# Split the DMA work over two issuing engines: P-transposes alone in a flat loop on sync, x loads and output stores on scalar

A Trainium2 kernel in raw Bass, reviewed for correctness before it was run.

## The reference

~~~python
import numpy as np
import jax
import jax.numpy as jnp
def _softmax(x, axis=-1):
    return jax.nn.softmax(x, axis=axis)
def _gelu(x):
    return jax.nn.gelu(x, approximate=True)
def _silu(x):
    return jax.nn.silu(x)
def _sigmoid(x):
    return jax.nn.sigmoid(x)
def _layernorm(x, axis=-1, eps=1e-5):
    m = jnp.mean(x, axis=axis, keepdims=True)
    v = jnp.var(x, axis=axis, keepdims=True)
    return (x - m) / jnp.sqrt(v + eps)
def _scatter_add(tgt, idx, src, axis=0):
    return tgt.at[idx].add(src)
def _segment_sum(src, seg, n):
    return jax.ops.segment_sum(src, seg, n)
kernel_name = 'mk_adj_resnorm_d1_adj_512_f7b6cd'
def setup_inputs(seed: int = 0):
    np.random.seed(seed)
    _w = jnp.asarray
    def _rec_inputs():
        import jax
        import jax.numpy as jnp
        _gk = jax.random.key(seed)
        x = 7.34e-05 + 1 * jax.random.normal(jax.random.fold_in(_gk, 1), (16, 1024, 512), jnp.float32)
        _a = jax.random.bernoulli(jax.random.fold_in(_gk, 2), 0.03125, (1024, 1024))
        _a = jnp.logical_or(_a, jnp.swapaxes(_a, -1, -2))
        _a = jnp.logical_or(_a, jnp.eye(1024, dtype=bool))
        _af = _a.astype(jnp.float32)
        adj = _af
        return x, adj
    x, adj = _rec_inputs()
    def _L0_gnn_setup():
        import jax, jax.numpy as jnp
        import numpy as np
        B, N, D, H = (16, 1025, 512, 8)
        LN_EPS = 1e-05
        def _make_mask(key, n):
            n_proto = n - 1
            adj = jax.random.bernoulli(key, 0.03, (n_proto, n_proto)).astype(jnp.float32)
            adj = jnp.clip(adj + adj.T + jnp.eye(n_proto, dtype=jnp.float32), 0.0, 1.0)
            mask = jnp.zeros((n, n), dtype=jnp.float32)
            mask = mask.at[0, :].set(1.0).at[:, 0].set(1.0)
            mask = mask.at[1:, 1:].set(adj)
            return mask
        key = jax.random.key(seed)
        ks = jax.random.split(key, 7)
        s = 1.0 / np.sqrt(D)
        return {'x': jax.random.normal(ks[0], (B, N, D), dtype=jnp.float32), 'w_qkv': jax.random.uniform(ks[1], (D, 3 * D), dtype=jnp.float32, minval=-s, maxval=s), 'w_proj': jax.random.uniform(ks[2], (D, D), dtype=jnp.float32, minval=-s, maxval=s), 'b_proj': jnp.zeros((D,), dtype=jnp.float32), 'ln_gamma': jnp.ones((D,), dtype=jnp.float32), 'ln_beta': jnp.zeros((D,), dtype=jnp.float32), 'attn_mask': _make_mask(ks[3], N)}
    _L0_gnn_all = _L0_gnn_setup()
    _L0_gnn_in = {k: v for k, v in _L0_gnn_all.items() if k in ('w_qkv', 'w_proj', 'b_proj', 'ln_gamma', 'ln_beta', )}
    del _L0_gnn_all
    return {
        "x": x,
        "adj": adj,
        "L0_gnn_w_qkv": _L0_gnn_in["w_qkv"],
        "L0_gnn_w_proj": _L0_gnn_in["w_proj"],
        "L0_gnn_b_proj": _L0_gnn_in["b_proj"],
        "L0_gnn_ln_gamma": _L0_gnn_in["ln_gamma"],
        "L0_gnn_ln_beta": _L0_gnn_in["ln_beta"],
    }
def reference(x, adj, L0_gnn_w_qkv, L0_gnn_w_proj, L0_gnn_b_proj, L0_gnn_ln_gamma, L0_gnn_ln_beta):
    import jax
    import jax.numpy as jnp
    def _L0_gnn_ref(x, w_qkv, w_proj, b_proj, ln_gamma, ln_beta, attn_mask):
        import jax, jax.numpy as jnp
        import numpy as np
        B, N, D, H = (16, 1025, 512, 8)
        LN_EPS = 1e-05
        def _make_mask(key, n):
            n_proto = n - 1
            adj = jax.random.bernoulli(key, 0.03, (n_proto, n_proto)).astype(jnp.float32)
            adj = jnp.clip(adj + adj.T + jnp.eye(n_proto, dtype=jnp.float32), 0.0, 1.0)
            mask = jnp.zeros((n, n), dtype=jnp.float32)
            mask = mask.at[0, :].set(1.0).at[:, 0].set(1.0)
            mask = mask.at[1:, 1:].set(adj)
            return mask
        b, n, d = x.shape
        hd = d // H
        scale = hd ** (-0.5)
        qkv = (x @ w_qkv).reshape(b, n, 3, H, hd).transpose(2, 0, 3, 1, 4)
        q, k, v = (qkv[0], qkv[1], qkv[2])
        attn = jnp.einsum('bhnd,bhmd->bhnm', q, k) * scale
        attn = jnp.where(attn_mask[None, None] == 0, -jnp.inf, attn)
        attn = jax.nn.softmax(attn, axis=-1)
        o = jnp.einsum('bhnm,bhmd->bhnd', attn, v).transpose(0, 2, 1, 3).reshape(b, n, d)
        o = o @ w_proj + b_proj
        mu = jnp.mean(o, axis=-1, keepdims=True)
        var = jnp.mean(jnp.square(o - mu), axis=-1, keepdims=True)
        ln = (o - mu) * jax.lax.rsqrt(var + LN_EPS) * ln_gamma + ln_beta
        return o + ln
    x = _layernorm(x + _L0_gnn_ref(x, L0_gnn_w_qkv, L0_gnn_w_proj, L0_gnn_b_proj, L0_gnn_ln_gamma, L0_gnn_ln_beta, adj), axis=-1)
    return x
_drawn_inputs = setup_inputs
def setup_inputs(seed=0):
    import zlib
    import numpy as np
    out = dict(_drawn_inputs(seed))
    spreads = {'L0_gnn_b_proj': (0.0, 0.1), 'L0_gnn_ln_gamma': (1.0, 0.2), 'L0_gnn_ln_beta': (0.0, 0.1)}
    factors = {}
    for name, (base, spread) in spreads.items():
        noise = np.random.default_rng([zlib.crc32(name.encode()), seed]).standard_normal(out[name].shape)
        drawn = base * np.exp(spread * noise) if base else spread * noise
        out[name] = jnp.asarray(drawn.astype(out[name].dtype))
    for name, factor in factors.items():
        out[name] = (out[name] * factor).astype(out[name].dtype)
    return out
~~~

## The kernel before

This version passed the check below.

~~~python
from contextlib import ExitStack
import concourse.bass as bass
from concourse import mybir
F32, F16, BF16 = mybir.dt.float32, mybir.dt.float16, mybir.dt.bfloat16
ALU = mybir.AluOpType
ACT = mybir.ActivationFunctionType
P = 128
B, N, D, H = 16, 1024, 512, 8
HD = D // H
T = N // P
KC = D // P
CH = 512
PAIRS = H // 2
UNITS = PAIRS * T
HEADS = 2 * UNITS
QUARTERS = 4
SLOTS = UNITS * QUARTERS
RING = 4
WSCALE = 256.0
UNSCALE = 1.0 / WSCALE
SCALE = HD ** -0.5
NEG = -1.0e30
EPS = 1e-5
BIAS_LO = 32
NXT, CUR, PRV = "next", "current", "previous"
ORDER = [
    ("QK", 4, CUR), ("QK", 5, CUR), ("QK", 6, CUR), ("OT", 7, PRV), ("PJ", 0, PRV), ("QK", 7, CUR),
    ("PJ", 1, PRV), ("PJ", 2, PRV), ("QK", 8, CUR), ("PJ", 3, PRV), ("QK", 9, CUR), ("OT", 0, CUR),
    ("PJ", 4, PRV), ("QK", 10, CUR), ("PJ", 5, PRV), ("QK", 11, CUR), ("PJ", 6, PRV), ("PJ", 7, PRV),
    ("QK", 12, CUR), ("OT", 1, CUR), ("QK", 13, CUR), ("QK", 14, CUR), ("OT", 2, CUR), ("QK", 15, CUR),
    ("OT", 3, CUR), ("XT", 0, NXT), ("XT", 1, NXT), ("V", 0, NXT), ("V", 1, NXT), ("XT", 2, NXT),
    ("XT", 3, NXT), ("XT", 4, NXT), ("XT", 5, NXT), ("OT", 4, CUR), ("V", 2, NXT), ("XT", 6, NXT),
    ("XT", 7, NXT), ("V", 3, NXT), ("QK", 0, NXT), ("V", 4, NXT), ("QK", 1, NXT), ("OT", 5, CUR),
    ("V", 5, NXT), ("QK", 2, NXT), ("V", 6, NXT), ("QK", 3, NXT), ("OT", 6, CUR), ("V", 7, NXT),
]
MATMULS = {"XT": KC, "OT": T // 2, "QK": 3 * KC, "V": 3 * KC, "PJ": 3 * KC + 1}
COST = {"XT": 5, "OT": 5, "QK": 9, "V": 9, "PJ": 9}
def items_by_slot():
    items = [(t, i) for t in ORDER for i in range(MATMULS[t[0]])]
    total = sum(COST[t[0]] for t, _ in items)
    slots, spent = [[] for _ in range(SLOTS)], 0
    for t, i in items:
        slots[spent * SLOTS // total].append((t, i))
        spent += COST[t[0]]
    return slots
ITEMS = items_by_slot()
END_SLOT = {t: s for s in range(SLOTS) for t, i in ITEMS[s] if i == MATMULS[t[0]] - 1}
PJ_UNIT = [END_SLOT[("PJ", t, PRV)] // QUARTERS for t in range(T)]
def active(b, whose):
    if not isinstance(b, int):
        return True
    return {NXT: -1 <= b < B - 1, CUR: 0 <= b < B, PRV: 1 <= b <= B}[whose]
def turn_numbers(b, vector_only):
    def listed(body):
        return [t for t in ORDER if active(body, t[2]) and not (vector_only and t[0] == "PJ")]
    if isinstance(b, int):
        before = sum(len(listed(x)) for x in range(-1, b))
        return {t: (before, i) for i, t in enumerate(listed(b))}
    full = [t for t in ORDER if not (vector_only and t[0] == "PJ")]
    before = b * len(full) + (len(listed(-1)) + len(listed(0)) - len(full))
    return {t: (before, i) for i, t in enumerate(full)}
def plus(pair, k):
    return pair[0] + (pair[1] + k)
def parity(b, turn):
    before, i = turn_numbers(b if isinstance(b, int) else 1, False)[turn]
    return (before + i) % 2
def slot_items(b, s):
    return [(t, i) for t, i in ITEMS[s] if active(b, t[2])]
def turns_ended(b, s, later):
    found = []
    for t in ORDER:
        at = END_SLOT[t] + later
        body = b - 1 if at >= SLOTS else b
        if at % SLOTS == s and active(body, t[2]):
            found.append((body, t))
    return found
def owner(b, whose):
    return {NXT: b + 1, CUR: b, PRV: b - 1}[whose]
def is_batch(b):
    return not isinstance(b, int) or 0 <= b < B
def unit_before(b, u, back):
    return (b, u - back) if u >= back else (b - 1, u - back + UNITS)
def wait(eng, sem, value):
    if isinstance(value, int) and value <= 0:
        return
    eng.wait_ge(sem, value)
def wait_alone(eng, sem, value):
    if isinstance(value, int) and value <= 0:
        return
    eng.wait_ge(sem, value)
    eng.nop(nofuse=True)
def attention_block(nc, x, adj, w_qkv, w_proj, b_proj, gamma, beta, out):
    x_pairs = x.rearrange("b (t two p) d -> (b t) p two d", two=2, p=P)
    out_pairs = out.rearrange("b (t two p) d -> (b t) p two d", two=2, p=P)
    with ExitStack() as ctx:
        def sb(name, shape, dt):
            return ctx.enter_context(nc.sbuf_tensor(name, shape, dt))
        def sem(name):
            return ctx.enter_context(nc.semaphore(name))
        def sems(name, n):
            return [sem(f"{name}{i}") for i in range(n)]
        mask_q = sb("mask_q", [P, T, N], BF16)
        w_hi = sb("w_hi", [P, KC, 3 * D], F16)
        w_lo = sb("w_lo", [P, KC, 3 * D], F16)
        wp_hi = sb("wp_hi", [P, KC, D], F16)
        wp_lo = sb("wp_lo", [P, KC, D], F16)
        xt_hi = sb("xt_hi", [P, KC, N], F16)
        xt_lo = sb("xt_lo", [P, KC, N], F16)
        x_nat = sb("x_nat", [P, 4, D], F32)
        qk_hi = sb("qk_hi", [P, 2, 2, N], F16)
        qk_lo = sb("qk_lo", [P, 2, 2, N], F16)
        KEYS, QUERIES = 0, 1
        v_both = sb("v_both", [P, 2, T, H, 2 * HD], F16)
        p32 = sb("p32", [P, RING, N], F32)
        p_hi = sb("p_hi", [P, RING, N], F16)
        p_lo = sb("p_lo", [P, RING, N], F16)
        pt_hi = sb("pt_hi", [P, RING, T, P], F16)
        pt_lo = sb("pt_lo", [P, RING, T, P], F16)
        o_pair = sb("o_pair", [P, 2, T, P], F32)
        ot_hi = sb("ot_hi", [P, KC, N], F16)
        ot_lo = sb("ot_lo", [P, KC, N], F16)
        row_min = sb("row_min", [P, RING], F32)
        row_sum = sb("row_sum", [P, 2 * RING], F32)
        recip = sb("recip", [P, 2, 2], F32)
        y = sb("y", [P, 2, D], F32)
        ln_t = sb("ln_t", [P, D], F32)
        stats = sb("stats", [P, 2, 6], F32)
        mv = sb("mv", [P, 2, 3], F32)
        norm = sb("norm", [P, 2], F32)
        minus_half = sb("minus_half", [P, 1], F32)
        gamma_b = sb("gamma_b", [P, D], F32)
        beta_b = sb("beta_b", [P, D], F32)
        ones = sb("ones", [P, P], F16)
        bias_rows = sb("bias_rows", [P, D], F16)
        ident = sb("ident", [P, P], F32)
        staging = v_both[:, :, :, :, :].rearrange("p a t h d -> p (a t h d)").bitcast(F32)
        w_in = staging[:, 0:KC * 3 * D].rearrange("p (k n) -> p k n", k=KC)
        wp_in = ot_lo[:, :, :].rearrange("p k n -> p (k n)").bitcast(F32).rearrange("p (k n) -> p k n", k=KC)
        adj_in = o_pair[:, :, :, :].rearrange("p a t n -> p a (t n)")
        def pb(name, banks):
            return ctx.enter_context(nc.psum_tensor(name, [P, banks * CH], F32))
        scores = [pb("scores_a", 2), pb("scores_b", 2)]
        pv_bank = [pb(f"pv_bank{i}", 1) for i in range(2)]
        side = [pb(f"side{i}", 1) for i in range(2)]
        w_loaded, wp_loaded, const_loaded = sem("w_loaded"), sem("wp_loaded"), sem("const_loaded")
        adj_loaded = sems("adj_loaded", 2)
        ident_zero, ident_ready, half_set = sem("ident_zero"), sem("ident_ready"), sem("half_set")
        bias_ready, bias_zero = sem("bias_ready"), sem("bias_zero")
        w_hi_ready, w_ready, mask_ready = sem("w_hi_ready"), sem("w_ready"), sem("mask_ready")
        x_loaded, stored = sems("x_loaded", 2), sems("stored", 2)
        s_ready, min_done, exp_done = sem("s_ready"), sem("min_done"), sem("exp_done")
        hi_done, lo_done = sem("hi_done"), sem("lo_done")
        hi_turned, lo_turned = sems("hi_turned", RING), sems("lo_turned", RING)
        pv_done, recip_done, o_done = sem("pv_done"), sem("recip_done"), sem("o_done")
        side_ready, side_act, side_dve = sem("side_ready"), sem("side_act"), sem("side_dve")
        xr_biased, sum1_done, sum2_done = sem("xr_biased"), sem("sum1_done"), sem("sum2_done")
        stat_a, stat_b = sem("stat_a"), sem("stat_b")
        sigma_a, sigma_b = sem("sigma_a"), sem("sigma_b")
        scaled_done, out_ready = sem("scaled_done"), sem("out_ready")
        block = ctx.enter_context(nc.Block())
        def bodies(eng, body):
            body(-1, 1)
            body(0, 0)
            with eng.Fori(1, B - 2, 2) as b:
                body(b, 1)
                body(b + 1, 0)
            body(B - 1, 1)
            body(B, 0)
        def first(b):
            return isinstance(b, int) and b < 0
        def head(b, u, ab):
            return b * HEADS + (2 * u + ab)
        def turned(b, u, ab):
            return b * (16 * HEADS // RING) + 16 * ((2 * u + ab) // RING)
        def x_count(b, kind, k):
            if isinstance(b, int) and b <= 0:
                return (b + 1) * 32 + 16 * (k + 1)
            if isinstance(b, int) and b == B:
                return b * 64 - 32 + 16 * (k + 1)
            return b * 64 + ((0 if kind == "LN" else 32) + 16 * (k + 1))
        def tiles_before(b):
            return b * T - T
        @block.sync
        def _(sp):
            def load_for_xt(b, tp):
                if not active(b, NXT):
                    return
                if tp >= 2:
                    wait_alone(sp, side_ready, plus(turn_numbers(b, False)[("XT", 2 * tp - 3, NXT)], 1))
                elif active(b, PRV):
                    wait_alone(sp, stored[tp], b * 32)
                elif b == 0:
                    wait_alone(sp, side_ready, plus(turn_numbers(-1, False)[("XT", 2 * tp + 5, NXT)], 1))
                sp.dma_start(x_nat[:, 2 * (tp % 2):2 * (tp % 2) + 2, :], x_pairs[(b + 1) * (T // 2) + tp, :, :, :]
                             ).then_inc(x_loaded[tp % 2], 16)
            def load_for_ln(b, tp):
                if not active(b, PRV):
                    return
                if tp >= 2:
                    wait_alone(sp, stored[tp % 2], b * 32 - 16)
                elif isinstance(b, int) and b == B:
                    wait_alone(sp, stored[tp], (B - 1) * 32)
                else:
                    wait_alone(sp, side_ready, plus(turn_numbers(b - 1, False)[("XT", 2 * tp + 5, NXT)], 1))
                sp.dma_start(x_nat[:, 2 * (tp % 2):2 * (tp % 2) + 2, :], x_pairs[(b - 1) * (T // 2) + tp, :, :, :]
                             ).then_inc(x_loaded[tp % 2], 16)
            def store(b, tp):
                if not active(b, PRV):
                    return
                wait_alone(sp, out_ready, tiles_before(b) + (2 * tp + 2))
                sp.dma_start(out_pairs[(b - 1) * (T // 2) + tp, :, :, :], x_nat[:, 2 * (tp % 2):2 * (tp % 2) + 2, :]
                             ).then_inc(stored[tp % 2], 16)
            load_for_xt(-1, 0)
            load_for_xt(-1, 1)
            for kc in range(KC):
                sp.dma_start(w_in[:, kc, :], w_qkv[kc * P:(kc + 1) * P, :]).then_inc(w_loaded, 16)
            for t in range(2):
                sp.dma_start(adj_in[:, t, :], adj[t * P:(t + 1) * P, :]).then_inc(adj_loaded[t], 16)
            load_for_xt(-1, 2)
            load_for_xt(-1, 3)
            for kc in range(KC):
                sp.dma_start(wp_in[:, kc, :], w_proj[kc * P:(kc + 1) * P, :]).then_inc(wp_loaded, 16)
            for dst, src in ((gamma_b, gamma), (beta_b, beta)):
                sp.dma_start(dst[:, :], src.rearrange("(o n) -> o n", o=1).broadcast_to([P, D])).then_inc(const_loaded, 16)
            for row in (0, BIAS_LO):
                sp.dma_start(ln_t[row:row + 1, :], b_proj.rearrange("(o n) -> o n", o=1)).then_inc(const_loaded, 16)
            for t in range(2, T):
                sp.wait_ge(mask_ready, t - 1)
                sp.dma_start(adj_in[:, t % 2, :], adj[t * P:(t + 1) * P, :]).then_inc(adj_loaded[t % 2], 16)
            def turn_hi(b, u, ab):
                slot = (2 * u + ab) % RING
                wait_alone(sp, hi_done, head(b, u, ab) + 1)
                wait_alone(sp, pv_done, head(b, u, ab) - (RING - 1))
                sp.dma_start_transpose(pt_hi[:, slot, :, :], p_hi[:, slot, :]).then_inc(hi_turned[slot], 16)
            def turn_lo(b, u, ab):
                slot = (2 * u + ab) % RING
                wait_alone(sp, lo_done, head(b, u, ab) + 1)
                sp.dma_start_transpose(pt_lo[:, slot, :, :], p_lo[:, slot, :]).then_inc(lo_turned[slot], 16)
            def body(b, par):
                for u in range(UNITS):
                    ub, uk = unit_before(b, u, 1)
                    if is_batch(ub):
                        for ab in range(2):
                            turn_hi(ub, uk, ab)
                    for tp in range(T // 2):
                        if u == (0, 1)[tp] if tp < 2 else u == PJ_UNIT[2 * tp - 3] + 4:
                            load_for_ln(b, tp)
                        if u == (PJ_UNIT[2 * tp + 1] + 4):
                            store(b, tp)
                    if is_batch(ub):
                        for ab in range(2):
                            turn_lo(ub, uk, ab)
                    if not first(b):
                        for tp, at in ((0, PJ_UNIT[5] + 5), (1, PJ_UNIT[7] + 4),
                                       (2, END_SLOT[("XT", 1, NXT)] // QUARTERS + 1),
                                       (3, END_SLOT[("XT", 3, NXT)] // QUARTERS + 1)):
                            if u == at:
                                load_for_xt(b, tp)
            bodies(sp, body)
            for i in range(2):
                sp.wait_ge(stored[i], 16 * B * T // 4)
        @block.tensor
        def _(pe):
            pe.wait_ge(ident_ready, 1)
            def side_matmul(b, turn, i):
                kind, idx, whose = turn
                bank = side[parity(b, turn)]
                batch = owner(b, whose)
                if i == 0:
                    number = turn_numbers(b, False)[turn]
                    wait(pe, side_act, plus(number, -1))
                    all_turns = list(turn_numbers(b, False))
                    at = all_turns.index(turn)
                    before = len([t for t in all_turns[:at] if t[0] != "PJ"])
                    behind = 0 if at and all_turns[at - 1][0] == "PJ" else 1
                    base = next(iter(turn_numbers(b, True).values()))[0]
                    wait(pe, side_dve, base + (before - behind))
                k, part = min(i // 3, KC - 1), i % 3
                if kind == "XT":
                    if i == 0 and idx % 2 == 0:
                        pe.wait_ge(x_loaded[idx // 2 % 2], x_count(b, "XT", idx // 4))
                    mm = nc.tensor.transpose(bank[:, i * P:(i + 1) * P], x_nat[:, idx % 4, i * P:(i + 1) * P], ident[:, :])
                elif kind == "OT":
                    pair, half = idx // 2, idx % 2
                    if i == 0:
                        pe.wait_ge(o_done, batch * UNITS + (8 * pair + 4 * half + 4))
                    mm = nc.tensor.transpose(bank[:, i * P:(i + 1) * P], o_pair[:, pair % 2, half * 4 + i, :], ident[:, :])
                elif kind == "QK":
                    if i == 0 and idx == 0:
                        pe.wait_ge(side_dve, plus(turn_numbers(b, True)[("XT", T - 1, NXT)], 1))
                    g = idx % 4
                    col = (idx // 4) * P + (D if g < 2 else 0)
                    w = (w_hi, w_hi, w_lo)[part]
                    xt = (xt_hi, xt_lo, xt_hi)[part]
                    mm = nc.tensor.matmul(bank[:, :], w[:, k, col:col + P], xt[:, k, (g % 2) * CH:(g % 2 + 1) * CH],
                                          start=(i == 0), stop=(i == 3 * KC - 1))
                else:
                    if kind == "V":
                        rows, w, cols = (xt_hi, xt_lo, xt_hi)[part], (w_hi, w_hi, w_lo)[part], slice(2 * D, 3 * D)
                        if i == 0:
                            if first(b) and idx == 0:
                                pe.wait_ge(w_ready, 2 * KC)
                            pe.wait_ge(side_dve, plus(turn_numbers(b, True)[("XT", idx, NXT)], 1))
                    else:
                        rows, w, cols = (ot_hi, ot_lo, ot_hi)[part], (wp_hi, wp_hi, wp_lo)[part], slice(0, D)
                        if i == 0 and idx == 0:
                            pe.wait_ge(side_dve, plus(turn_numbers(b, True)[("OT", 7, PRV)], 1))
                    if i < 3 * KC:
                        mm = nc.tensor.matmul(bank[:, :], rows[:, k, idx * P:(idx + 1) * P], w[:, k, cols],
                                              start=(i == 0), stop=(i == MATMULS[kind] - 1))
                    else:
                        mm = nc.tensor.matmul(bank[:, :], ones[:, :], bias_rows[:, :], start=False, stop=True)
                if i == MATMULS[kind] - 1:
                    mm.then_inc(side_ready, 1)
            def unit_scores(b, u):
                pair, qt = u // T, u % T
                sl = pair % 2
                made_in = b - 1 if pair == 0 else b
                whose = NXT if pair == 0 else CUR
                if qt == 0:
                    wait_alone(pe, side_dve, plus(turn_numbers(made_in, True)[("QK", 4 * pair + 2, whose)], 1))
                if qt == 4:
                    wait_alone(pe, side_dve, plus(turn_numbers(made_in, True)[("QK", 4 * pair + 3, whose)], 1))
                wait_alone(pe, exp_done, head(b, u, 0))
                q = slice(qt * P, (qt + 1) * P)
                for n, (left, right) in enumerate(((qk_hi, qk_hi), (qk_hi, qk_lo), (qk_lo, qk_hi))):
                    for half in range(2):
                        keys = slice(half * CH, (half + 1) * CH)
                        for ab in range(2):
                            rows = slice(ab * HD, (ab + 1) * HD)
                            mm = nc.tensor.matmul(scores[ab][:, keys], left[rows, sl, QUERIES, q],
                                                  right[rows, sl, KEYS, keys], start=(n == 0), stop=(n == 2))
                mm.then_inc(s_ready, 1)
            def times_v(b, par, u, ab):
                ub, uk = unit_before(b, u, 2)
                if not is_batch(ub):
                    return
                vp = par if u >= 2 else 1 - par
                slot = (2 * uk + ab) % RING
                h = 2 * (uk // T) + ab
                bank = pv_bank[uk % 2]
                wait_alone(pe, hi_turned[slot], turned(ub, uk, ab) + 16)
                wait_alone(pe, lo_turned[slot], turned(ub, uk, ab) + 16)
                if ab == 0:
                    wait_alone(pe, o_done, ub * UNITS + (uk - 1))
                    if uk == 0:
                        wait_alone(pe, side_dve, plus(turn_numbers(b - 1, True)[("V", T - 1, NXT)], 1))
                o = bank[:, ab * HD:(ab + 1) * HD]
                for kt in range(T):
                    hi, lo = pt_hi[:, slot, kt, :], pt_lo[:, slot, kt, :]
                    v_hi, v_lo = v_both[:, vp, kt, h, 0:HD], v_both[:, vp, kt, h, HD:2 * HD]
                    nc.tensor.matmul(o, hi, v_hi, start=(kt == 0 and ab == 0), stop=False, skip_group_check=True)
                    nc.tensor.matmul(o, hi, v_lo, start=False, stop=False, skip_group_check=True)
                    mm = nc.tensor.matmul(o, lo, v_hi, start=False, stop=(kt == T - 1), skip_group_check=True)
                mm.then_inc(pv_done, 1)
            def body(b, par):
                if isinstance(b, int) and b == 0:
                    pe.wait_ge(w_ready, 4 * KC)
                    pe.wait_ge(bias_ready, 4)
                for u in range(UNITS):
                    if active(b, CUR):
                        unit_scores(b, u)
                    for j in range(QUARTERS):
                        if j % 2:
                            times_v(b, par, u, j // 2)
                        for turn, i in slot_items(b, u * QUARTERS + j):
                            side_matmul(b, turn, i)
            bodies(pe, body)
        @block.scalar
        def _(act):
            def prepare_weights():
                act.wait_ge(w_loaded, 16 * KC)
                for kc in range(KC):
                    nc.scalar.activation(w_hi[:, kc, :], w_in[:, kc, :], ACT.Copy, scale=WSCALE).then_inc(w_hi_ready, 1)
            def prepare_projection():
                act.wait_ge(wp_loaded, 16 * KC)
                for kc in range(KC):
                    nc.scalar.activation(wp_hi[:, kc, :], wp_in[:, kc, :], ACT.Copy, scale=WSCALE).then_inc(w_hi_ready, 1)
                act.wait_ge(const_loaded, 64)
                act.wait_ge(bias_zero, 1)
                nc.scalar.activation(bias_rows[0:1, :], ln_t[0:1, :], ACT.Copy, scale=WSCALE).then_inc(bias_ready, 1)
                nc.scalar.activation(ot_hi[BIAS_LO:BIAS_LO + 1, 0, 0:D], ln_t[BIAS_LO:BIAS_LO + 1, :], ACT.Copy,
                                     scale=WSCALE).then_inc(bias_ready, 1)
            def side_out(b, par, turn):
                kind, idx, whose = turn
                batch = owner(b, whose)
                bank = side[parity(b, turn)]
                if kind == "QK":
                    pair, part = idx // 4, idx % 4
                    used = batch * UNITS + (T * (pair - 2) + 4 if part == 2 else T * (pair - 1))
                    wait(act, s_ready, used)
                elif kind == "OT" and idx < 2 and active(b, PRV):
                    wait(act, side_ready, plus(turn_numbers(b, False)[("PJ", 4 * idx + 3, PRV)], 1))
                elif kind == "V" and idx == 0:
                    wait(act, pv_done, b * HEADS)
                elif kind == "PJ" and idx >= 2:
                    act.wait_ge(sum1_done, tiles_before(b) + (idx - 1))
                    act.wait_ge(scaled_done, tiles_before(b) + (idx - 1))
                act.wait_ge(side_ready, plus(turn_numbers(b, False)[turn], 1))
                if kind == "XT":
                    nc.scalar.activation(xt_hi[:, :, idx * P:(idx + 1) * P], bank[:, :].rearrange("p (k q) -> p k q", k=KC),
                                         ACT.Copy).then_inc(side_act, 1)
                elif kind == "OT":
                    nc.scalar.activation(ot_hi[:, idx // 2, (idx % 2) * CH:(idx % 2 + 1) * CH], bank[:, :],
                                         ACT.Copy).then_inc(side_act, 1)
                elif kind == "QK":
                    nc.scalar.activation(qk_hi[:, pair % 2, KEYS if part < 2 else QUERIES, (part % 2) * CH:(part % 2 + 1) * CH],
                                         bank[:, :], ACT.Copy, scale=UNSCALE).then_inc(side_act, 1)
                elif kind == "V":
                    nc.scalar.activation(v_both[:, 1 - par, idx, :, 0:HD], bank[:, :].rearrange("p (h d) -> p h d", h=H),
                                         ACT.Copy, scale=UNSCALE).then_inc(side_act, 1)
                else:
                    nc.scalar.activation(y[:, idx % 2, :], bank[:, :], ACT.Copy, scale=UNSCALE).then_inc(side_act, 1)
            def exponential(b, u, ab):
                slot = (2 * u + ab) % RING
                wait(act, lo_done, head(b, u, ab) - (RING - 1))
                act.wait_ge(min_done, head(b, u, ab) + 1)
                nc.scalar.activation(p32[:, slot, :], scores[ab][:, :], ACT.Exp, bias=row_min[:, slot:slot + 1], scale=-1.0,
                                     accum_out=row_sum[:, (2 * u + ab) % (2 * RING):(2 * u + ab) % (2 * RING) + 1]
                                     ).then_inc(exp_done, 1)
            def high_part(b, u, ab):
                ub, uk = unit_before(b, u, 1)
                if not is_batch(ub):
                    return
                slot = (2 * uk + ab) % RING
                wait(act, hi_turned[slot], turned(ub, uk, ab))
                act.wait_ge(exp_done, head(ub, uk, ab) + 1)
                nc.scalar.activation(p_hi[:, slot, :], p32[:, slot, :], ACT.Copy).then_inc(hi_done, 1)
            def body(b, par):
                for u in range(UNITS):
                    for j in range(QUARTERS):
                        s = u * QUARTERS + j
                        if first(b) and s == END_SLOT[("XT", 1, NXT)] + 2:
                            prepare_weights()
                        if first(b) and s == END_SLOT[("V", 3, NXT)] + 2:
                            prepare_projection()
                        if j < 2:
                            high_part(b, u, j)
                        elif active(b, CUR):
                            exponential(b, u, j - 2)
                        for body_of, turn in turns_ended(b, s, 1):
                            side_out(body_of, par if s else 1 - par, turn)
            bodies(act, body)
        @block.vector
        def _(dve):
            nc.vector.memset(bias_rows[:, :], 0.0).then_inc(bias_zero, 1)
            nc.vector.memset(ones[:, :], 1.0).then_inc(bias_ready, 1)
            def prepare_weights():
                for kc in range(KC):
                    dve.wait_ge(w_hi_ready, kc + 1)
                    nc.vector.scalar_tensor_tensor(w_lo[:, kc, :], w_in[:, kc, :], WSCALE, w_hi[:, kc, :],
                                                   ALU.mult, ALU.subtract).then_inc(w_ready, 2)
            def prepare_mask(t):
                dve.wait_ge(adj_loaded[t % 2], 16 * (t // 2 + 1))
                nc.vector.tensor_scalar(mask_q[:, t, :], adj_in[:, t % 2, :], 0.0, NEG, ALU.is_equal, ALU.mult
                                        ).then_inc(mask_ready, 1)
            def prepare_projection():
                for kc in range(KC):
                    dve.wait_ge(w_hi_ready, KC + kc + 1)
                    nc.vector.scalar_tensor_tensor(wp_lo[:, kc, :], wp_in[:, kc, :], WSCALE, wp_hi[:, kc, :],
                                                   ALU.mult, ALU.subtract).then_inc(w_ready, 2)
                dve.wait_ge(bias_ready, 3)
                nc.vector.scalar_tensor_tensor(bias_rows[BIAS_LO:BIAS_LO + 1, :], ln_t[BIAS_LO:BIAS_LO + 1, :],
                                               WSCALE, ot_hi[BIAS_LO:BIAS_LO + 1, 0, 0:D], ALU.mult, ALU.subtract
                                               ).then_inc(bias_ready, 1)
            def side_out(b, par, turn):
                kind, idx, whose = turn
                if kind == "PJ":
                    return
                bank = side[parity(b, turn)]
                dve.wait_ge(side_act, plus(turn_numbers(b, False)[turn], 1))
                if kind == "XT":
                    at = slice(idx * P, (idx + 1) * P)
                    nc.vector.tensor_tensor(xt_lo[:, :, at], bank[:, :].rearrange("p (k q) -> p k q", k=KC),
                                            xt_hi[:, :, at], ALU.subtract).then_inc(side_dve, 1)
                elif kind == "OT":
                    at = slice((idx % 2) * CH, (idx % 2 + 1) * CH)
                    nc.vector.tensor_tensor(ot_lo[:, idx // 2, at], bank[:, :], ot_hi[:, idx // 2, at],
                                            ALU.subtract).then_inc(side_dve, 1)
                elif kind == "QK":
                    pair, part = idx // 4, idx % 4
                    what, at = KEYS if part < 2 else QUERIES, slice((part % 2) * CH, (part % 2 + 1) * CH)
                    nc.vector.scalar_tensor_tensor(qk_lo[:, pair % 2, what, at], bank[:, :], UNSCALE,
                                                   qk_hi[:, pair % 2, what, at], ALU.mult, ALU.subtract).then_inc(side_dve, 1)
                else:
                    nc.vector.scalar_tensor_tensor(v_both[:, 1 - par, idx, :, HD:2 * HD],
                                                   bank[:, :].rearrange("p (h d) -> p h d", h=H), UNSCALE,
                                                   v_both[:, 1 - par, idx, :, 0:HD], ALU.mult, ALU.subtract
                                                   ).then_inc(side_dve, 1)
            def take_max(b, u, ab):
                slot = (2 * u + ab) % RING
                if isinstance(b, int) and b == 0 and u < T and ab == 0:
                    dve.wait_ge(mask_ready, u + 1)
                if ab == 0:
                    wait_alone(dve, s_ready, b * UNITS + (u + 1))
                nc.vector.tensor_tensor_reduce(out=scores[ab][:, :], in0=scores[ab][:, :], in1=mask_q[:, u % T, :],
                                               scale=-SCALE, scalar=3.0e38, op0=ALU.add, op1=ALU.min,
                                               accum_out=row_min[:, slot:slot + 1]).then_inc(min_done, 1)
            def normalise(b, u):
                ub, uk = unit_before(b, u, 3)
                if not is_batch(ub):
                    return
                pair, qt = uk // T, uk % T
                sums = row_sum[:, (2 * uk) % (2 * RING):(2 * uk) % (2 * RING) + 2]
                dve.wait_ge(pv_done, head(ub, uk, 2))
                nc.vector.reciprocal(recip[:, uk % 2, :], sums).then_inc(recip_done, 1)
                if qt % 4 == 0:
                    half = qt // 4
                    if pair >= 2:
                        dve.wait_ge(side_ready, plus(turn_numbers(b, False)[("OT", 2 * (pair - 2) + half, CUR)], 1))
                    elif pair == 1 and half == 1:
                        if active(b, PRV):
                            dve.wait_ge(side_ready, plus(turn_numbers(b, False)[("OT", 7, PRV)], 1))
                    elif active(b, PRV):
                        dve.wait_ge(side_ready, plus(turn_numbers(b - 1, False)[("OT", 4 + 2 * pair + half, CUR)], 1))
                dve.wait_ge(recip_done, ub * UNITS + (uk + 1))
                nc.vector.tensor_tensor(o_pair[:, pair % 2, qt, :].rearrange("p (a d) -> p a d", a=2),
                                        pv_bank[uk % 2][:, 0:P].rearrange("p (a d) -> p a d", a=2),
                                        recip[:, uk % 2, :].rearrange("p (a o) -> p a o", o=1).broadcast_to([P, 2, HD]),
                                        ALU.mult).then_inc(o_done, 1)
            def ln_stats(which, src, done, n, part):
                if part == 0:
                    nc.vector.bn_stats(stats[:, which, :], src).then_inc(done, 1)
                elif part == 1:
                    wait_alone(dve, done, n * 3 + 1)
                    nc.vector.bn_aggr(mv[:, which, 0:2], stats[:, which, :]).then_inc(done, 1)
                else:
                    dve.wait_ge(done, n * 3 + 2)
                    nc.vector.tensor_scalar(mv[:, which, 2:3], mv[:, which, 1:2], EPS, None, ALU.add).then_inc(done, 1)
            def layer_norm_parts(b, u, j):
                for t in range(T):
                    at = u - PJ_UNIT[t]
                    n = tiles_before(b) + t
                    yt, xr = y[:, t % 2, :], x_nat[:, t % 4, :]
                    if (at, j) == (1, 0):
                        dve.wait_ge(side_act, plus(turn_numbers(b, False)[("PJ", t, PRV)], 1))
                        if t:
                            dve.wait_ge(sum2_done, n)
                        ln_stats(0, yt, stat_a, n, 0)
                    if (at, j) == (1, 1):
                        ln_stats(0, yt, stat_a, n, 1)
                    if (at, j) == (1, 2):
                        ln_stats(0, yt, stat_a, n, 2)
                    if (at, j) == (1, 3):
                        dve.wait_ge(stat_a, n * 3 + 3)
                        nc.vector.scalar_tensor_tensor(ln_t[:, :], yt, mv[:, 0, 0:1], gamma_b[:, :], ALU.subtract, ALU.mult
                                                       ).then_inc(scaled_done, 1)
                    if (at, j) == (2, 0):
                        dve.wait_ge(scaled_done, n + 1)
                        dve.wait_ge(sum1_done, n + 1)
                        dve.wait_ge(sigma_a, n + 1)
                        nc.vector.scalar_tensor_tensor(xr, ln_t[:, :], norm[:, 0:1], xr, ALU.mult, ALU.add
                                                       ).then_inc(sum2_done, 1)
                    if (at, j) == (2, 3):
                        dve.wait_ge(sum2_done, n + 1)
                        if t:
                            dve.wait_ge(out_ready, n)
                        ln_stats(1, xr, stat_b, n, 0)
                    if (at, j) == (3, 0):
                        ln_stats(1, xr, stat_b, n, 1)
                    if (at, j) == (3, 1):
                        ln_stats(1, xr, stat_b, n, 2)
                    if (at, j) == (3, 3):
                        dve.wait_ge(sigma_b, n + 1)
                        nc.vector.tensor_scalar(xr, xr, mv[:, 1, 0:1], norm[:, 1:2], ALU.subtract, ALU.mult
                                                ).then_inc(out_ready, 1)
            def body(b, par):
                for u in range(UNITS):
                    for j in range(QUARTERS):
                        s = u * QUARTERS + j
                        if first(b) and s == END_SLOT[("XT", 1, NXT)] + 3:
                            prepare_weights()
                        if first(b) and s == END_SLOT[("V", 3, NXT)] + 3:
                            prepare_projection()
                        if first(b) and j == 3 and u >= UNITS - T:
                            prepare_mask(u - (UNITS - T))
                        for body_of, turn in turns_ended(b, s, 2):
                            side_out(body_of, par if s > 1 else 1 - par, turn)
                        if j in (1, 2) and active(b, CUR):
                            take_max(b, u, j - 1)
                        if j == 0:
                            normalise(b, u)
                        if active(b, PRV):
                            layer_norm_parts(b, u, j)
            bodies(dve, body)
        @block.gpsimd
        def _(pool):
            nc.gpsimd.memset(ident[:, :], 0.0).then_inc(ident_zero, 1)
            pool.wait_ge(ident_zero, 1)
            nc.gpsimd.affine_select(out=ident[:, :], in_=ident[:, :], compare_op=ALU.not_equal, fill=1.0, base=0,
                                    pattern=[[-1, P]], channel_multiplier=1).then_inc(ident_ready, 1)
            nc.gpsimd.memset(minus_half[:, :], -0.5).then_inc(half_set, 1)
            pool.wait_ge(half_set, 1)
            pool.wait_ge(const_loaded, 64)
            def low_part(b, u, ab):
                ub, uk = unit_before(b, u, 1)
                if not is_batch(ub):
                    return
                slot = (2 * uk + ab) % RING
                wait(pool, lo_turned[slot], turned(ub, uk, ab))
                pool.wait_ge(hi_done, head(ub, uk, ab) + 1)
                nc.gpsimd.tensor_tensor(p_lo[:, slot, :], p32[:, slot, :], p_hi[:, slot, :], ALU.subtract
                                        ).then_inc(lo_done, 1)
            def layer_norm_parts(b, u, j):
                for t in range(T):
                    at = u - PJ_UNIT[t]
                    n = tiles_before(b) + t
                    xr = x_nat[:, t % 4, :]
                    if (at, j) == (0, 1):
                        pool.wait_ge(x_loaded[t // 2 % 2], x_count(b, "LN", t // 4))
                        nc.gpsimd.tensor_tensor(xr, xr, beta_b[:, :], ALU.add).then_inc(xr_biased, 1)
                    if (at, j) == (1, 1):
                        pool.wait_ge(side_act, plus(turn_numbers(b, False)[("PJ", t, PRV)], 1))
                        pool.wait_ge(xr_biased, n + 1)
                        nc.gpsimd.tensor_tensor(xr, xr, y[:, t % 2, :], ALU.add).then_inc(sum1_done, 1)
                    if (at, j) == (1, 3):
                        pool.wait_ge(stat_a, n * 3 + 3)
                        nc.gpsimd.tensor_tensor(norm[:, 0:1], mv[:, 0, 2:3], minus_half[:, :], ALU.pow).then_inc(sigma_a, 1)
                    if (at, j) == (3, 1):
                        pool.wait_ge(stat_b, n * 3 + 3)
                        nc.gpsimd.tensor_tensor(norm[:, 1:2], mv[:, 1, 2:3], minus_half[:, :], ALU.pow).then_inc(sigma_b, 1)
            def body(b, par):
                for u in range(UNITS):
                    for j in range(QUARTERS):
                        if j % 2 == 0:
                            low_part(b, u, j // 2)
                        if active(b, PRV):
                            layer_norm_parts(b, u, j)
            bodies(pool, body)
_INS = ["x", "adj", "L0_gnn_w_qkv", "L0_gnn_w_proj", "L0_gnn_b_proj", "L0_gnn_ln_gamma", "L0_gnn_ln_beta"]
def kernel(**inputs):
    import numpy as np
    import concourse.bacc as bacc
    from concourse.bass_utils import run_bass_kernel_spmd
    nc = bacc.Bacc("TRN2", target_bir_lowering=False, num_devices=1)
    arrays, args = {}, []
    for name in _INS:
        a = np.ascontiguousarray(inputs[name])
        arrays[f"in_{name}"] = a
        args.append(nc.dram_tensor(f"in_{name}", a.shape, mybir.dt.from_np(a.dtype), kind="ExternalInput").ap())
    out = nc.dram_tensor("out_0", (B, N, D), F32, kind="ExternalOutput").ap()
    attention_block(nc, *args, out)
    r = run_bass_kernel_spmd(nc, [arrays], core_ids=[0])
    return r.results[0]["out_0"]
~~~

## The change

The sync engine used to issue both the P-transposes and the x loads and output stores, so a wait for a store or for the layer norm held back transposes that were ready. The change leaves the start-up loads and the transposes on sync, with the transposes in one loop over ring groups of four heads. The steady-state x loads and output stores move into the scalar engine's slot schedule through `transfers(b, u, j)`, with their waits unchanged.

~~~diff
--- before.py
+++ after.py
@@ -181,44 +181,20 @@
         def tiles_before(b):
             return b * T - T
         @block.sync
         def _(sp):
-            def load_for_xt(b, tp):
-                if not active(b, NXT):
-                    return
+            def load_first(tp):
                 if tp >= 2:
-                    wait_alone(sp, side_ready, plus(turn_numbers(b, False)[("XT", 2 * tp - 3, NXT)], 1))
-                elif active(b, PRV):
-                    wait_alone(sp, stored[tp], b * 32)
-                elif b == 0:
-                    wait_alone(sp, side_ready, plus(turn_numbers(-1, False)[("XT", 2 * tp + 5, NXT)], 1))
-                sp.dma_start(x_nat[:, 2 * (tp % 2):2 * (tp % 2) + 2, :], x_pairs[(b + 1) * (T // 2) + tp, :, :, :]
-                             ).then_inc(x_loaded[tp % 2], 16)
-            def load_for_ln(b, tp):
-                if not active(b, PRV):
-                    return
-                if tp >= 2:
-                    wait_alone(sp, stored[tp % 2], b * 32 - 16)
-                elif isinstance(b, int) and b == B:
-                    wait_alone(sp, stored[tp], (B - 1) * 32)
-                else:
-                    wait_alone(sp, side_ready, plus(turn_numbers(b - 1, False)[("XT", 2 * tp + 5, NXT)], 1))
-                sp.dma_start(x_nat[:, 2 * (tp % 2):2 * (tp % 2) + 2, :], x_pairs[(b - 1) * (T // 2) + tp, :, :, :]
-                             ).then_inc(x_loaded[tp % 2], 16)
-            def store(b, tp):
-                if not active(b, PRV):
-                    return
-                wait_alone(sp, out_ready, tiles_before(b) + (2 * tp + 2))
-                sp.dma_start(out_pairs[(b - 1) * (T // 2) + tp, :, :, :], x_nat[:, 2 * (tp % 2):2 * (tp % 2) + 2, :]
-                             ).then_inc(stored[tp % 2], 16)
-            load_for_xt(-1, 0)
-            load_for_xt(-1, 1)
+                    sp.wait_ge(side_ready, plus(turn_numbers(-1, False)[("XT", 2 * tp - 3, NXT)], 1))
+                sp.dma_start(x_nat[:, 2 * (tp % 2):2 * (tp % 2) + 2, :], x_pairs[tp, :, :, :]).then_inc(x_loaded[tp % 2], 16)
+            load_first(0)
+            load_first(1)
             for kc in range(KC):
                 sp.dma_start(w_in[:, kc, :], w_qkv[kc * P:(kc + 1) * P, :]).then_inc(w_loaded, 16)
             for t in range(2):
                 sp.dma_start(adj_in[:, t, :], adj[t * P:(t + 1) * P, :]).then_inc(adj_loaded[t], 16)
-            load_for_xt(-1, 2)
-            load_for_xt(-1, 3)
+            load_first(2)
+            load_first(3)
             for kc in range(KC):
                 sp.dma_start(wp_in[:, kc, :], w_proj[kc * P:(kc + 1) * P, :]).then_inc(wp_loaded, 16)
             for dst, src in ((gamma_b, gamma), (beta_b, beta)):
                 sp.dma_start(dst[:, :], src.rearrange("(o n) -> o n", o=1).broadcast_to([P, D])).then_inc(const_loaded, 16)
@@ -226,38 +202,22 @@
                 sp.dma_start(ln_t[row:row + 1, :], b_proj.rearrange("(o n) -> o n", o=1)).then_inc(const_loaded, 16)
             for t in range(2, T):
                 sp.wait_ge(mask_ready, t - 1)
                 sp.dma_start(adj_in[:, t % 2, :], adj[t * P:(t + 1) * P, :]).then_inc(adj_loaded[t % 2], 16)
-            def turn_hi(b, u, ab):
-                slot = (2 * u + ab) % RING
-                wait_alone(sp, hi_done, head(b, u, ab) + 1)
-                wait_alone(sp, pv_done, head(b, u, ab) - (RING - 1))
-                sp.dma_start_transpose(pt_hi[:, slot, :, :], p_hi[:, slot, :]).then_inc(hi_turned[slot], 16)
-            def turn_lo(b, u, ab):
-                slot = (2 * u + ab) % RING
-                wait_alone(sp, lo_done, head(b, u, ab) + 1)
-                sp.dma_start_transpose(pt_lo[:, slot, :, :], p_lo[:, slot, :]).then_inc(lo_turned[slot], 16)
-            def body(b, par):
-                for u in range(UNITS):
-                    ub, uk = unit_before(b, u, 1)
-                    if is_batch(ub):
-                        for ab in range(2):
-                            turn_hi(ub, uk, ab)
-                    for tp in range(T // 2):
-                        if u == (0, 1)[tp] if tp < 2 else u == PJ_UNIT[2 * tp - 3] + 4:
-                            load_for_ln(b, tp)
-                        if u == (PJ_UNIT[2 * tp + 1] + 4):
-                            store(b, tp)
-                    if is_batch(ub):
-                        for ab in range(2):
-                            turn_lo(ub, uk, ab)
-                    if not first(b):
-                        for tp, at in ((0, PJ_UNIT[5] + 5), (1, PJ_UNIT[7] + 4),
-                                       (2, END_SLOT[("XT", 1, NXT)] // QUARTERS + 1),
-                                       (3, END_SLOT[("XT", 3, NXT)] // QUARTERS + 1)):
-                            if u == at:
-                                load_for_xt(b, tp)
-            bodies(sp, body)
+            def turn_units(group):
+                for unit in range(2):
+                    for ab in range(2):
+                        slot = 2 * unit + ab
+                        wait_alone(sp, hi_done, group * RING + (slot + 1))
+                        wait_alone(sp, pv_done, group * RING + (slot + 1 - RING))
+                        sp.dma_start_transpose(pt_hi[:, slot, :, :], p_hi[:, slot, :]).then_inc(hi_turned[slot], 16)
+                    for ab in range(2):
+                        slot = 2 * unit + ab
+                        wait_alone(sp, lo_done, group * RING + (slot + 1))
+                        sp.dma_start_transpose(pt_lo[:, slot, :, :], p_lo[:, slot, :]).then_inc(lo_turned[slot], 16)
+            turn_units(0)
+            with sp.Fori(1, B * HEADS // RING) as group:
+                turn_units(group)
             for i in range(2):
                 sp.wait_ge(stored[i], 16 * B * T // 4)
         @block.tensor
         def _(pe):
@@ -425,8 +385,48 @@
                 slot = (2 * uk + ab) % RING
                 wait(act, hi_turned[slot], turned(ub, uk, ab))
                 act.wait_ge(exp_done, head(ub, uk, ab) + 1)
                 nc.scalar.activation(p_hi[:, slot, :], p32[:, slot, :], ACT.Copy).then_inc(hi_done, 1)
+            def load_for_xt(b, tp):
+                if not active(b, NXT):
+                    return
+                if tp >= 2:
+                    wait_alone(act, side_ready, plus(turn_numbers(b, False)[("XT", 2 * tp - 3, NXT)], 1))
+                elif active(b, PRV):
+                    wait_alone(act, stored[tp], b * 32)
+                elif b == 0:
+                    wait_alone(act, side_ready, plus(turn_numbers(-1, False)[("XT", 2 * tp + 5, NXT)], 1))
+                act.dma_start(x_nat[:, 2 * (tp % 2):2 * (tp % 2) + 2, :], x_pairs[(b + 1) * (T // 2) + tp, :, :, :]
+                             ).then_inc(x_loaded[tp % 2], 16)
+            def load_for_ln(b, tp):
+                if not active(b, PRV):
+                    return
+                if tp >= 2:
+                    wait_alone(act, stored[tp % 2], b * 32 - 16)
+                elif isinstance(b, int) and b == B:
+                    wait_alone(act, stored[tp], (B - 1) * 32)
+                else:
+                    wait_alone(act, side_ready, plus(turn_numbers(b - 1, False)[("XT", 2 * tp + 5, NXT)], 1))
+                act.dma_start(x_nat[:, 2 * (tp % 2):2 * (tp % 2) + 2, :], x_pairs[(b - 1) * (T // 2) + tp, :, :, :]
+                             ).then_inc(x_loaded[tp % 2], 16)
+            def store(b, tp):
+                if not active(b, PRV):
+                    return
+                wait_alone(act, out_ready, tiles_before(b) + (2 * tp + 2))
+                act.dma_start(out_pairs[(b - 1) * (T // 2) + tp, :, :, :], x_nat[:, 2 * (tp % 2):2 * (tp % 2) + 2, :]
+                             ).then_inc(stored[tp % 2], 16)
+            def transfers(b, u, j):
+                for tp in range(T // 2):
+                    if j == 1 and u == ((0, 1)[tp] if tp < 2 else PJ_UNIT[2 * tp - 3] + 4):
+                        load_for_ln(b, tp)
+                    if j == 1 and u == PJ_UNIT[2 * tp + 1] + 4:
+                        store(b, tp)
+                if not first(b):
+                    for tp, at in ((0, PJ_UNIT[5] + 5), (1, PJ_UNIT[7] + 4),
+                                   (2, END_SLOT[("XT", 1, NXT)] // QUARTERS + 1),
+                                   (3, END_SLOT[("XT", 3, NXT)] // QUARTERS + 1)):
+                        if j == 3 and u == at:
+                            load_for_xt(b, tp)
             def body(b, par):
                 for u in range(UNITS):
                     for j in range(QUARTERS):
                         s = u * QUARTERS + j
@@ -439,8 +439,9 @@
                         elif active(b, CUR):
                             exponential(b, u, j - 2)
                         for body_of, turn in turns_ended(b, s, 1):
                             side_out(body_of, par if s else 1 - par, turn)
+                        transfers(b, u, j)
             bodies(act, body)
         @block.vector
         def _(dve):
             nc.vector.memset(bias_rows[:, :], 0.0).then_inc(bias_zero, 1)
~~~

## The check

The check is the build for the chip, then a run in the instruction-level simulator with its race detector on. The run must end, and the outputs must be finite and agree with the reference within bounds. The ways it can end:

A. it passes
B. a data race: two accesses to the same memory (SBUF, PSUM or DRAM) that nothing orders, a PSUM bank conflict among them
C. a semaphore race: a wait that different increments can meet, or an increment or clear that is not ordered with a wait and can change what the wait sees
D. deadlock or hang: instructions wait on each other for ever, whether the build finds the cycle, the simulator stops, or the run times out
E. NaN or inf turns up in an output or on the way
F. wrong values: finite, but they differ from the reference by more than the check allows
G. a read of memory that was never written or still holds another tile's data, or an access out of bounds
H. the build refuses the kernel: no space, an operand or instruction that the hardware rules do not allow, or a check of the builder such as low-precision accumulation
I. the chip stops the program with an error

## The review, before the run

**Transposes on sync.** Head h = 64b + 2u + ab uses ring slot h % 4, so `slot = 2 * unit + ab` with h = 4·group + slot is the same numbering.
- `group * RING + (slot + 1)` is h+1, and `group * RING + (slot + 1 - RING)` is h−3, both as before. In group 0 the latter is ≤ 0 and skipped.
- `turn_units(0)` plus `Fori(1, 256)` makes 256 groups, or 1024 heads, if the end is exclusive and the step defaults to 1. The old `Fori(1, B - 2, 2)` fits an exclusive end but does not prove it. An inclusive end would hang on `hi_done` ≥ 1025.
- `pt_lo` reuse is covered by the `pv_done` wait of the same slot's hi transpose, earlier on sync. `p_hi` and `p_lo` reuse still waits on `hi_turned` and `lo_turned`.
- Only sync transposes, so the crossbar rule in the Trainium skill's "DMA: Bandwidth & Descriptors" page holds.

**x_nat ordering.** Each scalar DMA has its own `wait_alone`, so it does not lean on a wait attached to an ACTIVATE.
- XT loads 2 and 3 wait for XT1 and XT3, the last PE reads of their halves.
- XT loads 0 and 1 wait `stored[tp] >= 32b`, both stores of that half.
- LN loads 0 and 1 wait for XT5 and XT7 of the body before. At b = 16, where body 15 has no XT, they wait for 480 = 15·32.
- LN loads 2 and 3 wait `32b − 16`, the first store of that half.
- Stores wait `out_ready`, which follows Pool's adds through `sum1_done`.

**x_loaded now has two issuers.** `load_first` gives 32 per semaphore from sync. The first scalar load waits for XT5 or XT7, which PE ran after seeing 32, so two increments are never in flight together. Totals fit `x_count`: body 1 starts at 64, body 15 at 960, body 16 at 992 = 16·64 − 32. `stored` ends at 512 each, as sync's last wait asks.

**Deadlock on scalar, the place of least trust.** Scalar also makes the exponentials and PSUM copies that everyone needs. `PJ_UNIT` works out to [3,5,6,8,10,12,14,15].
- Stores sit at units 9, 12, 16, 19, j=1. They wait for DVE at units 8, 11, 15, 18, j=3, two slots earlier. That DVE slot needs scores of its own unit (exp of the unit before), pv of three units back, scalar copies at least three slots older than the store, and Pool's power at j=1 of its unit. None needs a later scalar instruction.
- At units 9 and 12 the `tp` loop issues the store before the LN load that waits for it. Pool needs those loads at units 10 and 14.
- XT loads 0 and 1 are at (17,3) and (19,3), after the stores at (16,1) and (19,1). PE first needs them at slots 77 and 86, units 19 and 21.
- XT load 2 at (20,3) waits for XT1, PE slot 78. XT load 3 at (22,3) waits for XT3, slot 87; XT3's bank needs V1's copy at scalar slot 86. Both precede the blocking point.
- Body 0 has no LN work; body 16 has no exponentials or XT loads.

**Ordering formerly inherited through sync.** PE's clock no longer includes sync's view of stores. Other shared buffers have their own chains: `y` by `sum1_done` and `scaled_done`, `norm` by `stat_a`/`stat_b`, `v_both` by `pv_done`, `ot_hi` by `side_ready`, `row_min` by `exp_done` through PE's scores, and `p32` by `lo_done`. No pair was found that relied on sync. Scalar has gained waits and lost none.

**Build.** The skill's DMA page allows plain HWDGE copies from ACT. Register offsets are the expressions sync used, now on scalar's own loop value. Largest row index is (14+1)·4+3 = 63 of 64. Shapes, tiles and PSUM use are unchanged.

**Numerics.** Unchanged.

Chances: A 87%, B 3%, C 2%, D 4%, E 0.5%, F 1%, G 0.5%, H 1.5%, I 0.5%.

Forecast: A

## The result

The version passed the check. It also gave the right result on a Trainium2 chip.

## An earlier try

An earlier version of this change failed with a data race:

~~~text
RaceCondition: Single-core race (core 0)
WRITE(x_nat) without proper synchronization with prior op READ(x_nat) which is PE instruction #33, but this WRITE is only synchronized with PE instructions through #32. The current op is SDMA packets on HWDGE queue of SP (qSPDynamicHW) engines 0,1,2,3,4,5,6,7,8,9,10,11,12,13,14,15 (#9 on engine 0).
Prior Instruction I-211 :  PE Matmult wait:S[x_loaded1]>=16 out=[dt.float32@side0_set:[[512, 128], [1, 128]]] in=[dt.float32@ident_set:[[128, 128], [1, 128]], dt.float32@x_nat_set+1024:[[2048, 128], [1, 128]]] start_tensor_calc=True stop_tensor_calc=True is_transpose=True tile_size=(128, 128) tile_position=(0, 0) 
Current Instruction I-63 :  SP DMACopy wait:S[side_ready]>=4 out=[dt.float32@x_nat_set+1024:[[2048, 128], [512, 2], [1, 512]]] in=[dt.float32@in_x_set+393216:[[512, 128], [65536, 2], [1, 512]]] queue=qSPDynamicHW mode=Copy oob_is_err=True cce_op=AluOpType.bypass single_packet=False ant_dge_precooked=True  update:S[x_loaded1]+=16
~~~

From that version to this one:

~~~diff
--- before.py
+++ after.py
@@ -184,7 +184,7 @@
         def _(sp):
             def load_first(tp):
                 if tp >= 2:
-                    sp.wait_ge(side_ready, 2 * tp - 2)
+                    sp.wait_ge(side_ready, plus(turn_numbers(-1, False)[("XT", 2 * tp - 3, NXT)], 1))
                 sp.dma_start(x_nat[:, 2 * (tp % 2):2 * (tp % 2) + 2, :], x_pairs[tp, :, :, :]).then_inc(x_loaded[tp % 2], 16)
             load_first(0)
             load_first(1)
~~~

## Why

The earlier try decides the start-up loads. `load_first(3)` overwrites `x_nat[:, 2:4, :]`, which holds x tiles 2 and 3, so it must follow turn XT3.

Body -1 runs only the `NXT` turns: XT0, XT1, V0, V1, XT2, XT3 and so on, numbered from 0. XT3 is therefore number 5 and needs `side_ready` at 6.

The earlier `2 * tp - 2` gives 2 for `tp = 2`, which is right because XT1 is number 1. For `tp = 3` it gives 4, which is only the end of V1.

The report agrees. XT0, XT1, V0 and V1 make 4 + 4 + 12 + 12 = 32 matmuls, and the write was "only synchronized with PE instructions through #32". Instruction #33 is then the first transpose of XT2. Its `x_nat_set+1024` is tile slot 2 (2 · 512), and it waits `x_loaded1` at 16. The source offset 393216 is row 768, the third pair counted from 0.

`plus(turn_numbers(-1, False)[("XT", 2 * tp - 3, NXT)], 1)` gives 2 and 6, so both loads follow the last read of their half. This line is the only difference between the failing and the passing version.

**Two issuers on `x_loaded`.** Sync raises each of the two to 32. In body 0 scalar's loads 0 and 1 wait for XT5 and XT7 of body -1, which PE ran after seeing 32. The increments of the two queues on one semaphore are thus ordered.

**Steady-state `x_nat`.** Each half is used in turn by LN loads, stores and XT loads, and every step keeps its own wait:
- LN loads 0 and 1 wait for XT5 and XT7, or for `stored` when `b == B`.
- LN loads 2 and 3 wait for `b * 32 - 16`.
- XT loads 0 and 1 wait for `b * 32`, and XT loads 2 and 3 wait for XT1 and XT3.
- Stores wait for `out_ready`.

**Scalar's program order.** Scalar now waits for stores that it issues itself. At units 9 and 12 the loop in `transfers` reaches `store(b, 0)` or `store(b, 1)` before `load_for_ln(b, 2)` or `load_for_ln(b, 3)`, because `tp` ascends. With the load placed before the store in code order, scalar would wait for `stored` at 16 in body 1. Only its own later store raises that, so it would wait for ever (not run).

The `out_ready` waits are safe for a similar reason. The store at slot 37 needs DVE's slot 35, which needs only scalar work placed earlier.

**The flat transpose loop.** One peeled group and `sp.Fori(1, B * HEADS // RING)` give 1 + 255 = 256 groups, or 1024 heads. Since `RING` is 4, head 4·group + slot always lands in `slot`. An inclusive end would have waited for `hi_done` at 1025, which nothing reaches. The completed run with right values is consistent with an exclusive end. In group 0 the `pv_done` threshold is a Python integer at or below zero, and `wait_alone` drops it.

**What stays open.** Apart from the start-up wait, no run left out any of these lines, so the need for each rests on counting. No timing is shown, so whether the move made the kernel faster is not settled.

## On a chip

The version gave the right result on a chip, but one such run does not measure how close its DMAs come to each other. The "DMA: Bandwidth & Descriptors" page of the Trainium skill states that two DMAs in flight on one semaphore can satisfy a wait before the first has fully landed. What rules this out for `x_loaded` is the code's waits, not a run.

## The review in hindsight

The forecast was right. The deciding steps were the table of `x_nat` waits with real numbers, the 256-group count, and the slot-by-slot trace of scalar against DVE.

There is one real gap. The review says "XT loads 2 and 3 wait for XT1 and XT3, the last PE reads of their halves" and speaks of `load_first` only as giving "32 per semaphore from sync". It never works out the start-up wait as 2 and 6. The expression is the one the old `load_for_xt` used with `b` = -1, but `load_first` is rewritten code, and the review does not compare the two. The earlier try failed exactly there, with 4 in place of 6. Listing the `NXT` turns of `ORDER` shows V0 and V1 between XT1 and XT2, so that number is easy to get wrong.

The place named for least trust, a deadlock on scalar, was a reasonable choice for this diff, and the trace that closed it holds.

## What to carry to other kernels

When a wait counts turns on a shared semaphore, list every turn that raises it before trusting a closed formula. Here `2 * tp - 2` was right for the first value and short by two for the second, because V turns lie between the XT turns. When DMAs move to another engine's queue, check prologue copies with the same care as the loop. Also check that an engine which waits for its own transfer issues that transfer earlier in its own program order.
